# A change to a kernel

A Trainium2 kernel in raw Bass. Each change is traced through the code before it is run; then its result is given, and at the end why.

## The inputs

From the reference program:

~~~python
kernel_name = 'mk_perceiver_d4_seqx_r8_930c6c'
~~~

The reference program's inputs, by name, type and shape:

~~~text
x: float32 [32, 32, 128]
ctx_1024: float32 [32, 257, 128]
mask_SxS2_bk0: bool [32, 257]
L0_xattn_Wq_w: float32 [128, 128]
L0_xattn_Wq_b: float32 [128]
L0_xattn_Wkv_w: float32 [8, 128, 32]
L0_xattn_Wkv_b: float32 [8, 32]
L0_xattn_Wo_w: float32 [128, 128]
L0_xattn_Wo_b: float32 [128]
L0_attn_qkv_w: float32 [128, 384]
L0_attn_qkv_b: float32 [384]
L0_attn_out_w: float32 [128, 128]
L0_attn_out_b: float32 [128]
L0_ffn_rhs: float32 [128, 128]
L1_xattn_Wq: float32 [128, 128]
L1_xattn_Wkv: float32 [128, 256]
L1_attn_Wqk: float32 [128, 128]
L1_attn_bqk: float32 [128]
L1_attn_gamma: float32 [2, 128]
L1_attn_beta: float32 [2, 128]
L1_attn_Wv: float32 [128, 128]
L1_attn_bv: float32 [128]
L1_attn_rel_emb: float32 [32, 1]
L1_ffn_ln1_w: float32 [128]
L1_ffn_ln1_b: float32 [128]
L1_ffn_q_w: float32 [128, 128]
L1_ffn_q_b: float32 [128]
L1_ffn_k_w: float32 [128, 128]
L1_ffn_k_b: float32 [128]
L1_ffn_v_w: float32 [128, 128]
L1_ffn_v_b: float32 [128]
L1_ffn_o_w: float32 [128, 128]
L1_ffn_o_b: float32 [128]
L1_ffn_ln2_w: float32 [128]
L1_ffn_ln2_b: float32 [128]
L1_ffn_router_w: float32 [128, 16]
L1_ffn_fc1_w: float32 [16, 128, 512]
L1_ffn_fc1_b: float32 [16, 512]
L1_ffn_fc2_w: float32 [16, 512, 128]
L1_ffn_fc2_b: float32 [16, 128]
L2_xattn_W_ih: float32 [512, 256]
L2_xattn_W_hh: float32 [512, 128]
L2_xattn_b_ih: float32 [512]
L2_xattn_b_hh: float32 [512]
L2_xattn_Wq: float32 [128, 128]
L2_xattn_Wout: float32 [128, 256]
L2_xattn_b_out: float32 [128]
L2_attn_W_kv_down: float32 [128, 128]
L2_attn_W_k_up: float32 [128, 128]
L2_attn_W_v_up: float32 [128, 128]
L2_attn_W_q: float32 [128, 128]
L2_attn_W_q_rope: float32 [128, 32]
L2_attn_W_k_rope: float32 [128, 32]
L2_attn_W_o: float32 [128, 128]
L2_ffn_wq: float32 [128, 128]
L2_ffn_bq: float32 [128]
L2_ffn_wk: float32 [128, 128]
L2_ffn_bk: float32 [128]
L2_ffn_wv: float32 [128, 128]
L2_ffn_bv: float32 [128]
L2_ffn_wo: float32 [128, 128]
L2_ffn_bo: float32 [128]
L2_ffn_ln1_g: float32 [128]
L2_ffn_ln1_b: float32 [128]
L2_ffn_ln2_g: float32 [128]
L2_ffn_ln2_b: float32 [128]
L2_ffn_wr: float32 [128, 8]
L2_ffn_w1: float32 [8, 128, 512]
L2_ffn_b1: float32 [8, 512]
L2_ffn_w2: float32 [8, 512, 128]
L2_ffn_b2: float32 [8, 128]
L3_xattn_Wq: float32 [128, 128]
L3_xattn_bq: float32 [128]
L3_xattn_Wk: float32 [128, 128]
L3_xattn_bk: float32 [128]
L3_xattn_Wv: float32 [128, 128]
L3_xattn_bv: float32 [128]
L3_attn_Wq: float32 [128, 128]
L3_attn_Wk: float32 [128, 128]
L3_attn_Wv: float32 [128, 128]
L3_attn_Wo: float32 [128, 128]
L3_ffn_gate: float32 [128, 8]
L3_ffn_W1: float32 [8, 128, 256]
L3_ffn_b1: float32 [8, 256]
L3_ffn_W2: float32 [8, 256, 128]
L3_ffn_b2: float32 [8, 128]
~~~

## The kernel

This version passes the check below. Parts that the changes do not touch are left out, as marked.

~~~python
from contextlib import ExitStack
import numpy as np
import concourse.bass as bass
from concourse import mybir
F32 = mybir.dt.float32
BF16 = mybir.dt.bfloat16
ALU = mybir.AluOpType
ACT = mybir.ActivationFunctionType
AX = mybir.AxisListType
P = 128
D = 128
BATCH = 32
SEQ = 32
KEYS = 257
# ... lines 15 to 17 left out
BANK = 512
GROUP = BANK // P
GROUPS = TILES // GROUP
KCH = 86
# ... lines 22 to 30 left out
FIRST = 1
# ... lines 32 to 40 left out
        rows = 4 * dk
# ... lines 42 to 54 left out
    inv = (1.0 / 10000.0 ** (np.arange(0, 32, 2, dtype=np.float32) / 32)).astype(np.float32)
# ... lines 56 to 58 left out
    inv = (10000.0 ** (-np.arange(0, 8, 2, dtype=np.float32) / 8)).astype(np.float32)
# ... lines 60 to 142 left out
    rows = np.zeros((BATCH, 3 * KCH, D), np.float32)
    rows[:, :KEYS] = ctx
    return rows.reshape(BATCH, 3, KCH, D).transpose(2, 0, 1, 3)
class Env:
    def __init__(self, nc, stack):
        self.nc, self.stack, self.n, self.next_sem = nc, stack, 0, FIRST_SEM
    def sb(self, stack, name, shape, dt=F32):
        self.n += 1
        return stack.enter_context(self.nc.sbuf_tensor(f"{name}_{self.n}", shape, dt))
    def sem(self, stack, name):
        self.n += 1
        self.next_sem += 1
        return stack.enter_context(self.nc.semaphore(f"{name}_{self.n}", num=self.next_sem - 1))
# ... lines 156 to 162 left out
    def w(self, name):
        a, b = self.wcols[name]
        return self.W[:, a:b]
# ... lines 166 to 168 left out
    def bank(self, b, n=BANK):
        return self.PS[:, b, 0:n]
def head_start(env, semaphores):
    with env.nc.Block() as block:
        @block.sync
        def _(sp):
            for sem in semaphores:
                sp.sem_inc(sem, FIRST)
def keep_busy(env, n, bank=7):
    for _ in range(n):
        env.nc.tensor.matmul(env.bank(bank), env.c("ident"), env.C[:, 0:BANK], start=True, stop=True)
# ... lines 180 to 182 left out
def over(ap, axis, shape):
    return ap.unsqueeze(axis).broadcast_to(shape)
def norm_transpose(env, src, turned, keep=None, scale=None, shift=None, onward=None):
# ... lines 186 to 232 left out
                                        env.c("ident")).then_inc(tile_turned, 1)
# ... lines 234 to 253 left out
def self_attention(env, layer, R, qsrc, kvsrc, scale, causal=False, biases=True, rope=None, qk_rope=False):
# ... lines 255 to 258 left out
    spread, ident = env.c("spread8"), env.c("ident")
    PS = env.PS
    SCORES, TURNED, SUMS = ((0, 1), (2, 3)), (4, 5), (6, 7)
    UNITS = 2 * GROUPS
# ... lines 263 to 270 left out
        top = env.sb(s, "top", [P, UNITS, 2, GROUP, 4])
        inv = env.sb(s, "inv", [P, UNITS, 32])
# ... lines 273 to 286 left out
        S = {n: env.sem(s, n) for n in names}
# ... lines 288 to 359 left out
                def weigh(u):
                    g, half = u // 2, u % 2
                    if u == 0:
                        pe.wait_ge(S["act_values"], 1)
                        pe.wait_ge(S["dve_values"], 1)
                        pe.wait_ge(S["keys_ready"], 2)
                        pe.wait_ge(S["q_ready"], 2)
                    if u >= 2:
                        pe.wait_ge(S["att_ready"], u - 1)
                    for c in range(2):
                        pe.wait_ge(S["probsT_ready"], 2 * u + c + 1)
                        for t in range(GROUP):
                            at = (t * 2 + c) * 4 * E1
                            for b in range(PER_TILE):
                                last = nc.tensor.matmul(PS[32 * b:32 * b + 32, SUMS[half], at:at + 4 * E1],
                                                        probsT[:, u, c * GROUP + t, 32 * b:32 * b + 32],
                                                        v[:, b, g * GROUP + t, 2 * half + c, :, :], start=True, stop=True)
                    last.then_inc(S["weighed"], 1)
# ... lines 378 to 456 left out
                def exp(u):
                    act.wait_ge(S["shifted"], u + 1)
                    nc.scalar.activation(sc[:, u, :, :, :, :], sc[:, u, :, :, :, :], ACT.Exp, scale=scale
                                         ).then_inc(S["exped"], 1)
                def turned(u):
                    for c in range(2):
                        act.wait_ge(S["turned"], 2 * u + c + 1)
                        nc.scalar.copy(probsT[:, u, c * GROUP:(c + 1) * GROUP, :],
                                       PS[:, TURNED[c], :].rearrange("p (t r) -> p t r", t=GROUP)
                                       ).then_inc(S["probsT_ready"], 1)
# ... lines 467 to 548 left out
                    nc.vector.tensor_tensor(R[:, :, :], R[:, :, :], over(w("ob"), 1, [P, TILES, D]), ALU.add)
# ... lines 550 to 576 left out
def cross_attention(env, layer, X, ctxT, qT, dk, scale, biases):
    nc = env.nc
    env.stage()
    rows = 4 * dk
# ... lines 581 to 583 left out
    spread, own, fold, ident = env.c(f"spread{dk}"), env.c(f"own_head{dk}"), env.c("fold"), env.c("ident")
    PS = env.PS
    PADDED = 3 * KCH
    bank_of = lambda k, i: 4 * (k % 2) + i
    SUMS, INV, KEY, VALUE = 0, 1, 2, 3
# ... lines 589 to 593 left out
        probs = [env.sb(s, f"probs{y}", [P, n_c, PADDED]) for y in range(2)]
        probsT = [env.sb(s, f"probsT{y}", [KCH, n_c, 3, P]) for y in range(2)]
        ntop = [env.sb(s, f"minus_top{y}", [P, n_c]) for y in range(2)]
        total = [env.sb(s, f"total{y}", [P, n_c]) for y in range(2)]
        inv = [env.sb(s, f"inv{y}", [P, n_c]) for y in range(2)]
# ... lines 599 to 606 left out
        S = {n: env.sem(s, n) for n in names}
# ... lines 608 to 660 left out
                def weigh(k):
                    pe.wait_ge(S["dve_probsT"], (k + 1) * (n_c - 1))
                    pe.wait_ge(S["act_probsT"], k + 1)
                    for i in range(3):
                        for c in range(n_c):
                            last = nc.tensor.matmul(PS[row(c), bank_of(k, SUMS), 0:P], v[k % 2][:, i, row(c)],
                                                    probsT[k % 2][:, c, i, :], start=i == 0, stop=i == 2)
                    last.then_inc(S["weighed"], 1)
                    pe.wait_ge(S["inv_ready"], k + 1)
                    for c in range(n_c):
                        last = nc.tensor.matmul(PS[row(c), bank_of(k, INV), 0:SEQ], inv_own[k % 2][:, c, :], fold,
                                                start=True, stop=True)
                    last.then_inc(S["inv_turned"], 1)
# ... lines 674 to 702 left out
                def exp(k):
                    for c in range(n_c):
                        act.wait_ge(S["top_ready"], k * (n_c // 2) + c // 2 + 1)
                        nc.scalar.activation(probs[k % 2][:, c, 0:KEYS], PS[:, bank_of(k, c), 0:KEYS], ACT.Exp,
                                             bias=ntop[k % 2][:, c:c + 1], accum_out=total[k % 2][:, c:c + 1]
                                             ).then_inc(S["exped"], 1)
# ... lines 709 to 732 left out
                def turned(k, c):
                    dve.wait_ge(S["turned"], k * n_c + c + 1)
                    nc.vector.tensor_copy(probsT[k % 2][:, c, :, :],
                                          PS[0:KCH, bank_of(k, c), 0:3 * P].rearrange("p (i r) -> p i r", r=P)
                                          ).then_inc(S["dve_probsT"], 1)
# ... lines 738 to 766 left out
                    nc.vector.tensor_tensor(X[:, :, :], X[:, :, :], over(w("ob"), 1, [P, TILES, D]), ALU.add)
# ... lines 768 to 782 left out
def single_cross_attention(env, layer, X, ctxT, ctx_rows, rows_loaded, qT, mask, scale):
# ... lines 784 to 786 left out
    ident = env.c("ident")
    PS = env.PS
    SCORES, TURNED, SUMS, BACK, OUT = (0, 1), (2, 3), (4, 5), 6, 7
    Q, QB = (2, 3), 4
    PADDED = 3 * KCH
    with ExitStack() as s:
# ... lines 793 to 795 left out
        probs = [env.sb(s, f"probs{y}", [P, PADDED]) for y in range(2)]
        probsT = [env.sb(s, f"probsT{y}", [KCH, 3, P]) for y in range(2)]
        ntop = env.sb(s, "minus_top", [P, TILES])
        total = env.sb(s, "total", [P, TILES])
        inv = env.sb(s, "inv", [P, TILES])
        cx = [env.sb(s, f"ctx_sum{y}", [P, D]) for y in range(2)]
# ... lines 802 to 804 left out
        S = {n: env.sem(s, n) for n in names}
        with nc.Block() as block:
# ... lines 807 to 828 left out
                def weigh(t):
                    pe.wait_ge(S["probsT_ready"], t + 1)
                    if t == 0:
                        pe.wait_ge(S["qb_ready"], 1)
                        pe.wait_ge(rows_loaded, LOADED)
                    if t >= 2:
                        pe.wait_ge(S["cx_ready"], t - 1)
                    for i in range(3):
                        for j in range(PER_TILE):
                            r = slice(32 * j, 32 * j + 32)
                            last = nc.tensor.matmul(PS[r, SUMS[t % 2], 0:D], probsT[t % 2][:, i, r],
                                                    ctx_rows[:, t * PER_TILE + j, i, :], start=i == 0, stop=i == 2)
                    last.then_inc(S["weighed"], 1)
# ... lines 842 to 874 left out
                def exp(t):
                    act.wait_ge(S["top_ready"], t + 1)
                    if t >= 2:
                        act.wait_ge(S["turned"], t - 1)
                    nc.scalar.activation(probs[t % 2][:, :], sc[t % 2][:, :], ACT.Exp, bias=ntop[:, t:t + 1],
                                         accum_out=total[:, t:t + 1]).then_inc(S["exped"], 1)
# ... lines 881 to 903 left out
            def _(dve):
                def top(t):
                    dve.wait_ge(S["scored"], t + 1)
                    if t >= 2:
                        dve.wait_ge(S["exped"], t - 1)
                    nc.vector.scalar_tensor_tensor(sc[t % 2][:, 0:KEYS], PS[:, SCORES[t % 2], 0:KEYS], qb[:, t:t + 1],
                                                   mask[:, :], ALU.add, ALU.add).then_inc(S["biased"], 1)
                    dve.drain()
                    nc.vector.tensor_reduce(ntop[:, t:t + 1], sc[t % 2][:, 0:KEYS], AX.X, ALU.max, negate=True
                                            ).then_inc(S["top_ready"], 1)
                def turned(t):
                    dve.wait_ge(S["turned"], t + 1)
                    if t >= 2:
                        dve.wait_ge(S["weighed"], t - 1)
                    nc.vector.tensor_copy(probsT[t % 2][:, :, :],
                                          PS[0:KCH, TURNED[t % 2], 0:3 * P].rearrange("p (i r) -> p i r", r=P)
                                          ).then_inc(S["probsT_ready"], 1)
                    nc.vector.reciprocal(inv[:, t:t + 1], total[:, t:t + 1])
# ... lines 922 to 940 left out
def int8_matmul(env, X, z):
    nc = env.nc
    env.stage()
    PS = env.PS
    WT = env.w("L0f_T")
    ident = env.c("ident")
# ... lines 947 to 958 left out
        S = {n: env.sem(s, n) for n in names}
# ... lines 960 to 1017 left out
def laplacian_attention(env, X, zT, bias_in, bias_placed):
    nc = env.nc
    env.stage()
    PS = env.PS
    mu, std = float(np.sqrt(0.5)), float(np.sqrt(0.25 * np.pi))
    w = lambda n: env.w("L1a_" + n)
    SCORES, OUT = 4, (6, 7)
    blocks = [P, TILES, SEQ]
    with ExitStack() as s:
        bias = env.sb(s, "bias", [P, SEQ])
# ... lines 1028 to 1034 left out
        inv = env.sb(s, "inverse", blocks)
        cum = env.sb(s, "gelu", blocks)
        weights = env.sb(s, "weights_by_tile", [P, TILES, PER_TILE, SEQ])
        names = ("qk_projected", "qk_swished", "qk_ready", "v_projected", "v_biased", "v_ready", "scored", "sim_ready",
                 "gelu_ready", "weights_ready", "weighed")
        S = {n: env.sem(s, n) for n in names}
# ... lines 1041 to 1112 left out
def route(env, gates, gatesT, zT, router, n_experts, capacity, floor, factor, places=None):
    nc = env.nc
    env.stage()
    PS = env.PS
# ... lines 1117 to 1122 left out
        pr = env.sb(s, "probs", full)
# ... lines 1124 to 1126 left out
        S = {n: env.sem(s, n) for n in names}
# ... lines 1128 to 1220 left out
def experts(env, acc, zT, gates, gatesT, dram, b2, n_experts, hidden, func):
    nc = env.nc
    env.stage()
    PS = env.PS
    n_f = hidden // P
    cols = hidden + n_f * D + n_f
    units = 2 * n_f
    with ExitStack() as s:
# ... lines 1229 to 1232 left out
        S = {n: env.sem(s, n) for n in names}
        loaded = [env.sem(s, f"expert_loaded{i}") for i in range(2)]
        head_start(env, [S[n] for n in ("fc2_done", "hidden_ready", "added")])
        with nc.Block() as block:
# ... lines 1237 to 1245 left out
            def _(pe):
# ... lines 1247 to 1252 left out
                with pe.Fori(0, n_experts // 2) as i:
                    for x in range(2):
# ... lines 1255 to 1267 left out
                        for t in range(TILES):
# ... lines 1269 to 1272 left out
                            else:
                                pe.wait_ge(S["added"], FIRST + e * TILES)
# ... lines 1275 to 1280 left out
            def _(act):
                with act.Fori(0, n_experts // 2) as i:
                    for x in range(2):
                        e = i * 2 + x
                        act.wait_ge(loaded[x], i * 16 + 16)
                        act.wait_ge(S["fc2_done"], FIRST + i * 2 * TILES)
                        for u in range(units):
                            half, f = u // n_f, u % n_f
                            act.wait_ge(S["fc1_done"], e * units + u + 1)
                            nc.scalar.activation(h[x][:, f, half * BANK:(half + 1) * BANK], PS[:, u % 4, :], func,
                                                 bias=wt[x][:, hidden + n_f * D + f:hidden + n_f * D + f + 1]
                                                 ).then_inc(S["hidden_ready"], 1)
            @block.gpsimd
            def _(pool):
                with pool.Fori(0, n_experts // 2) as i:
                    for x in range(2):
                        pool.wait_ge(S["added"], FIRST + i * 2 * TILES)
# ... lines 1298 to 1300 left out
            def _(dve):
# ... lines 1302 to 1305 left out
                with dve.Fori(0, n_experts // 2) as i:
                    for x in range(2):
                        e = i * 2 + x
                        dve.wait_ge(S["gate_copied"], e + 1)
                        for t in range(TILES):
                            dve.wait_ge(S["fc2_done"], FIRST + e * TILES + t + 1)
# ... lines 1312 to 1314 left out
def dispatched_experts(env, acc, z, scale, shift, gates, gatesT, places, dram, b2, n_experts, hidden, func):
    nc = env.nc
    env.stage()
    PS = env.PS
    n_f = hidden // P
    cols = hidden + n_f * D + n_f
    XIN, Y, HIDDEN, BACK, OUT = 0, 1, 2, (3, 4), (5, 6)
    half_tiles = TILES // 2
    with ExitStack() as s:
# ... lines 1324 to 1327 left out
        h = env.sb(s, "hidden", [P, n_f, P])
# ... lines 1329 to 1333 left out
        S = {n: env.sem(s, n) for n in names}
        loaded = [env.sem(s, f"expert_loaded{i}") for i in range(2)]
        head_start(env, [S[n] for n in ("gated", "added")])
# ... lines 1337 to 1342 left out
        with nc.Block() as block:
# ... lines 1344 to 1352 left out
            def _(pe):
# ... lines 1354 to 1359 left out
                def turn(x):
                    for t in range(TILES):
                        last = nc.tensor.transpose(PS[:, BACK[t // half_tiles], t % half_tiles * P:(t % half_tiles + 1) * P],
                                                   slot_of[x][:, t, :], env.c("ident"))
                        if t % half_tiles == half_tiles - 1:
                            last.then_inc(S["turned"], 1)
# ... lines 1366 to 1372 left out
                def step(pair, e, x, after):
# ... lines 1374 to 1386 left out
                    pe.wait_ge(S["gated"], FIRST + e * 2)
# ... lines 1388 to 1403 left out
            def _(act):
                def arrive(e, x):
# ... lines 1406 to 1408 left out
                    act.wait_ge(S["turned"], e * 2 + 1)
                    nc.scalar.copy(slot_ofT[x][:, 0:BANK], env.bank(BACK[0])).then_inc(S["first_turned_copied"], 1)
                    act.wait_ge(S["fc1_done"], e + 1)
                    for f in range(n_f):
                        at = hidden + n_f * D + f
                        last = nc.scalar.activation(h[:, f, :], PS[:, HIDDEN, f * P:(f + 1) * P], func,
                                                    bias=wt[x][:, at:at + 1])
# ... lines 1416 to 1423 left out
            def _(dve):
                def know_slots(e, x):
                    mine = places[:, :, bass.ds(e, 1)] if not isinstance(e, int) else places[:, :, e:e + 1]
# ... lines 1427 to 1429 left out
                def second_back(e, x):
                    dve.wait_ge(S["turned"], e * 2 + 2)
                    nc.vector.tensor_copy(slot_ofT[x][:, BANK:2 * BANK], env.bank(BACK[1])
                                          ).then_inc(S["second_turned_copied"], 1)
                def step(pair, e, x, after):
# ... lines 1435 to 1440 left out
                    for half in range(2):
# ... lines 1442 to 1444 left out
                        dve.wait_ge(S["added"], FIRST + e * 2)
                        nc.vector.tensor_tensor(gated[half][:, :, :], env.bank(OUT[half]).rearrange("p (t d) -> p t d", d=D),
                                                gate.broadcast_to([P, half_tiles, D]), ALU.mult).then_inc(S["gated"], 1)
# ... lines 1448 to 1456 left out
            def _(pool):
                def step(pair, e, x, after):
                    for half in range(2):
                        mine = acc[:, half * half_tiles:(half + 1) * half_tiles, :]
                        pool.wait_ge(S["gated"], FIRST + e * 2 + half + 1)
                        nc.gpsimd.tensor_tensor(mine, mine, gated[half][:, :, :], ALU.add).then_inc(S["added"], 1)
# ... lines 1463 to 1468 left out
            for o in others:
                nc.vector.tensor_tensor(X[:, :, :], X[:, :, :], o[:, :, :], ALU.add)
                dve.drain()
def context_lstm(env, X, zT, ctxT):
    nc = env.nc
    env.stage()
    PS = env.PS
    w = lambda n: env.w("L2x_" + n)
# ... lines 1477 to 1519 stand in the diff
                nc.vector.tensor_scalar(w_h[:, 0:3 * P], w("hh")[:, 0:3 * P], 0.25, None, ALU.mult)
                nc.vector.tensor_scalar(w_h[:, 3 * P:4 * P], w("hh")[:, 3 * P:4 * P], 0.5, None, ALU.mult)
                nc.vector.tensor_scalar(w_a[:, 0:3 * P], w("iha")[:, 0:3 * P], 0.5, None, ALU.mult)
                nc.vector.tensor_copy(w_a[:, 3 * P:4 * P], w("iha")[:, 3 * P:4 * P])
                nc.vector.tensor_scalar(w_o[:, :], w("oh"), 0.5, None, ALU.mult)
# ... lines 1525 to 1540 stand in the diff
                    dve.wait_ge(S["rows_done"], n + 1)
# ... lines 1542 to 1548 stand in the diff
                    for b in (2 * n, 2 * n + 1):
                        if b >= 3:
                            pe.wait_ge(S["keys_ready"], b - 2)
                        nc.tensor.matmul(PS[:, b % 3, 0:KEYS], w("q"), ctxT[:, b, :], start=True, stop=True
                                         ).then_inc(S["keys_done"], 1)
                    if n >= 2:
                        pe.wait_ge(S["rows_ready"], n)
                    for x in range(4):
                        last = nc.tensor.matmul(PS[:, 6 + n % 2, x * D:(x + 1) * D],
# ... lines 1558 to 1566 stand in the diff
                    for half in range(2):
                        n = 2 * i + half
                        if n >= 3:
                            pe.wait_ge(S["gx_ready"], n - 2)
                        nc.tensor.matmul(PS[:, n % 3, :], w("ihx")[:, i * P:(i + 1) * P],
                                         zT[:, half * BANK:(half + 1) * BANK], start=True, stop=True
                                         ).then_inc(S["gx_done"], 1)
            @block.scalar
            def _(act):
                for b in range(BATCH):
                    act.wait_ge(S["keys_done"], b + 1)
                    nc.scalar.activation(keysT[:, b, :], PS[:, b % 3, 0:KEYS], ACT.Copy, scale=0.5
                                         ).then_inc(S["keys_ready"], 1)
                act.wait_ge(S["weights_ready"], 1)
                for i in range(4):
                    for half in range(2):
                        n = 2 * i + half
                        b = slice(half * BATCH // 2, (half + 1) * BATCH // 2)
                        act.wait_ge(S["gx_done"], n + 1)
                        nc.scalar.activation(gx[:, 0:SEQ, i, b].rearrange("p t b -> p b t"),
# ... lines 1587 to 1592 stand in the diff
                def by_columns(bank, cols, lhsT, rhs, start, stop):
                    for c in range(4):
# ... lines 1595 to 1743 stand in the diff
                flat = outs[:, :, :].rearrange("p b t -> p (b t)")
                for t in range(TILES):
                    last = nc.tensor.transpose(PS[:, 6 + t // 4, (t % 4) * P:(t % 4 + 1) * P],
                                               flat[:, t * P:(t + 1) * P], ident)
                last.then_inc(S["outs_turned"], 1)
            @block.vector
            def _(dve):
# ... lines 1751 to 1753 left out
def perceiver(nc, dram, wcols, ccols, x_in, out):
    with ExitStack() as top:
        env = Env(nc, top)
        env.wcols, env.ccols = wcols, ccols
        env.W = env.sb(top, "weights", [P, dram["weights"].shape[1]])
        env.C = env.sb(top, "constants", [P, dram["constants"].shape[1]])
        env.PS = top.enter_context(nc.psum_tensor("banks", [P, 8, BANK], F32))
        X = env.sb(top, "X", [P, TILES, D])
        zT = env.sb(top, "zT", [P, TOKENS])
        ctx_flat = env.sb(top, "ctxT", [P, BATCH * KEYS + 1])
        ctxT = ctx_flat[:, 0:BATCH * KEYS].rearrange("p (b k) -> p b k", k=KEYS)
        mask_in = env.sb(top, "mask_words", [P, KEYS, 2], mybir.dt.int32)
        mask = env.sb(top, "mask", [P, KEYS])
        env.same_place = env.sb(top, "same_place", [P, P], BF16)
        env.later = env.sb(top, "later_masked", [P, SEQ], BF16)
        env.v_own = env.sb(top, "v_own", [P, PER_TILE, TILES, 4, 4, E1])
# ... lines 1770 to 1774 left out
        x_loaded, ctx_loaded, rest_loaded, rows_loaded, buckets_loaded, bias_summed, bias_copied, \
            bias_stored, bias_placed, stored = (
            top.enter_context(nc.semaphore(n))
            for n in ("x_loaded", "ctx_loaded", "rest_loaded", "rows_loaded", "buckets_loaded", "bias_summed",
                      "bias_copied", "bias_stored", "bias_placed", "stored"))
        with nc.Block() as block:
            @block.sync
            def _(sp):
# ... lines 1783 to 1785 left out
                sp.dma_start(env.W[:, 0:first], dram["weights"][:, 0:first]).then_inc(x_loaded, 16)
                sp.dma_start(ctxT, dram["ctxT"]).then_inc(ctx_loaded, 16)
                sp.dma_start(env.W[:, first:], dram["weights"][:, first:]).then_inc(rest_loaded, 16)
# ... lines 1789 to 1852 left out
        def mixture(layer, n, hidden, capacity, func, scale, causal):
            eps = float(np.finfo(np.float32).eps)
            with ExitStack() as s:
                Y = env.sb(s, "Y", [P, TILES, D])
                acc = env.sb(s, "acc", [P, TILES, D])
                gates = env.sb(s, "gates", [P, TILES, n])
# ... lines 1859 to 1892 left out
        def level3():
            norm_transpose(env, X, zT)
            self_attention(env, "L3a_", X, zT, zT, 8 ** -0.5, causal=True, biases=False, rope="pair")
            with ExitStack() as s:
                acc = env.sb(s, "acc", [P, TILES, D])
                gates = env.sb(s, "gates", [P, TILES, 8])
# ... lines 1899 to 1910 left out
def kernel(**inputs):
# ... lines 1912 to 1914 left out
    weights, tables = packed_weights(inputs), constants()
# ... lines 1916 to 1920 left out
        return where, np.concatenate(list(parts.values()), axis=1)
    wcols, weights = columns(weights)
    ccols, tables = columns(tables)
    ctx = np.asarray(inputs["ctx_1024"])
    ctxT, ctx_rows = ctx.transpose(2, 0, 1), chunked_rows(ctx)
# ... lines 1926 to 1940 left out
~~~

## The check

Each version is built for the chip and then run in the instruction-level simulator with its race detector on. The run must end, and the outputs must be finite and agree with the reference within bounds. A version can fail by a data race, a semaphore race, a deadlock, NaN or inf, wrong values, a read of memory that it has not written, or a refusal by the build. The simulator fills memory that was never written with NaN and refuses most reads of bytes that still belong to an earlier tile.

## Change 1, to the kernel above

~~~diff
--- before.py
+++ after.py
@@ -1477,43 +1477,42 @@
     ident = env.c("ident")
     own_row = env.c("own_row").rearrange("p (i m) -> p i m", i=8)
     batch_of_row = env.c("batch_of_row")
-    GATES, CTX, OUT = (0, 7), 5, 6
-    TURNED, SCORES = (1, 2), (3, 4)
-    HALF = 4
+    GATES, CTX, SCORES, OUT, TURNED = (0, 7), (5, 1), (3, 4), 6, 2
+    HALF, OWN = 4, BATCH // 2
     with ExitStack() as s:
         keysT = env.sb(s, "scored_ctxT", [P, BATCH, KEYS])
         rows = env.sb(s, "projected_ctx", [P, BATCH, 2, D])
-        lastrow = env.sb(s, "projected_ctx_last", [P, D])
-        gx = env.sb(s, "gates_of_x", [P, SEQ + 1, 4, BATCH])
+        lastrow = [env.sb(s, f"projected_ctx_last{x}", [P, D]) for x in range(2)]
+        gx = env.sb(s, "gates_of_x", [P, SEQ, 4, BATCH])
         w_a = env.sb(s, "w_attn", [P, 4 * P])
         w_h = env.sb(s, "w_hidden", [P, 4 * P])
         w_o = env.sb(s, "w_out_hidden", [P, P])
         gb = env.sb(s, "gate_bias", [P, 4])
         outs = env.sb(s, "outs", [P, BATCH, SEQ])
-        attn = env.sb(s, "attn", [P, BATCH])
-        h2 = env.sb(s, "h2", [P, BATCH])
-        c2 = env.sb(s, "c2", [P, BATCH])
-        gt = env.sb(s, "gates_tanh", [P, 4, BATCH])
-        u = env.sb(s, "in_part", [P, BATCH])
-        f = env.sb(s, "kept_part", [P, BATCH])
-        tc = env.sb(s, "tanh_c", [P, BATCH])
-        gate_spread = env.sb(s, "out_gate_spread", [P, 4, 8, 8])
-        hbd = env.sb(s, "h_spread", [P, 4, 8, 8])
+        outs_by_half = outs[:, :, :].rearrange("p (j x i) t -> p j x i t", x=2, i=HALF)
+        h2 = [env.sb(s, f"h2{x}", [P, OWN]) for x in range(2)]
+        c2 = [env.sb(s, f"c2{x}", [P, OWN]) for x in range(2)]
+        gt = [env.sb(s, f"gates_tanh{x}", [P, 4, OWN]) for x in range(2)]
+        u = [env.sb(s, f"in_part{x}", [P, OWN]) for x in range(2)]
+        f = [env.sb(s, f"kept_part{x}", [P, OWN]) for x in range(2)]
+        tc = [env.sb(s, f"tanh_c{x}", [P, OWN]) for x in range(2)]
+        gate_spread = [env.sb(s, f"out_gate_spread{x}", [P, 4, HALF, HALF]) for x in range(2)]
+        hbd = [env.sb(s, f"h_spread{x}", [P, 4, HALF, HALF]) for x in range(2)]
         ntop = [env.sb(s, f"minus_top{x}", [P, 1]) for x in range(2)]
         total = [env.sb(s, f"total{x}", [P, 1]) for x in range(2)]
         inv = [env.sb(s, f"inv{x}", [P, 1]) for x in range(2)]
         probs = [env.sb(s, f"probs{x}", [P, KEYS]) for x in range(2)]
-        pT = [env.sb(s, f"probsT_spread{x}", [P, 2, 4, HALF, 8]) for x in range(2)]
-        share = env.sb(s, "inv_of_row", [P, 4, 8])
-        in_half = [env.sb(s, f"row_in_half{x}", [P, 1]) for x in range(2)]
-        last_prob = [env.sb(s, f"last_prob{x}", [P, 1]) for x in range(2)]
-        cx = env.sb(s, "ctx_sum", [P, D])
+        pT = [env.sb(s, f"probsT_spread{x}", [P, 2, 4, HALF, HALF]) for x in range(2)]
+        share = [env.sb(s, f"inv_of_row{x}", [P, 4, HALF]) for x in range(2)]
+        cx = [env.sb(s, f"ctx_sum{x}", [P, D]) for x in range(2)]
+        turner = env.sb(s, "turner", [P, 4, HALF, HALF])
+        mine = env.sb(s, "own_column", [P, 4, HALF, HALF])
+        row_of = batch_of_row.rearrange("p (j i) -> p j i", i=8)[:, :, 0:HALF]
         names = ("weights_ready", "gx_done", "gx_ready", "keys_done", "keys_ready", "rows_done", "rows_ready",
                  "gates_done", "tanh_ready", "c_ready", "tanh_c_ready", "h_ready", "h_spread", "scored",
                  "top_ready", "exped", "turned", "pT_ready", "summed", "cx_ready",
                  "out_done", "attn_ready", "outs_turned")
         S = {n: env.sem(s, n) for n in names}
-        head_start(env, [S["attn_ready"]])
         with nc.Block() as block:
             @block.vector
             def _(dve):
@@ -1525,16 +1524,16 @@
                 nc.vector.tensor_tensor(gb[:, :], w("bih"), w("bhh"), ALU.add)
                 dve.drain()
                 nc.vector.tensor_scalar(gb[:, 0:3], gb[:, 0:3], 0.5, None, ALU.mult).then_inc(S["weights_ready"], 1)
+                nc.vector.tensor_copy(mine[:, :, :, :], over(own_row[:, 0:HALF, 0:HALF], 1, [P, 4, HALF, HALF]))
+                dve.drain()
+                nc.vector.tensor_tensor(turner[:, :, :, :], row_of.unsqueeze(3).broadcast_to([P, 4, HALF, HALF]),
+                                        mine[:, :, :, :], ALU.mult)
                 for x in range(2):
-                    of_half = batch_of_row.rearrange("p (j i) -> p j i", i=8)[:, :, HALF * x:HALF * (x + 1)]
-                    nc.vector.tensor_reduce(in_half[x][:, :], of_half, AX.XY, ALU.add)
-                nc.vector.memset(attn[:, :], 0.0)
-                nc.vector.memset(h2[:, :], 0.0)
-                nc.vector.memset(c2[:, :], 0.0)
-                nc.vector.memset(gx[:, SEQ, :, :], 0.0)
+                    nc.vector.memset(h2[x][:, :], 0.0)
+                    nc.vector.memset(c2[x][:, :], 0.0)
                 nc.vector.memset(PS[:, SCORES[0], :], 0.0)
                 nc.vector.memset(PS[:, SCORES[1], :], 0.0)
-                nc.vector.memset(PS[:, CTX, :], 0.0)
+                nc.vector.memset(PS[:, CTX[0], :], 0.0)
                 dve.drain()
                 dve.sem_inc(S["rows_ready"], 1)
                 for n in range(BATCH // 2):
@@ -1542,7 +1541,8 @@
                     nc.vector.tensor_copy(rows[:, 2 * n:2 * n + 2, :, :].rearrange("p b c d -> p (b c d)"),
                                           PS[:, 6 + n % 2, :]).then_inc(S["rows_ready"], 1)
                 dve.wait_ge(S["rows_done"], BATCH // 2 + 1)
-                nc.vector.tensor_copy(lastrow[:, :], PS[:, CTX, 0:D])
+                for x in range(2):
+                    nc.vector.tensor_copy(lastrow[x][:, :], PS[:, CTX[0], x * D:(x + 1) * D])
             @block.tensor
             def _(pe):
                 for n in range(BATCH // 2):
@@ -1558,9 +1558,11 @@
                                                 ctxT[:, 2 * n + x // 2, x % 2 * P:(x % 2 + 1) * P], w("oc"),
                                                 start=True, stop=True)
                     last.then_inc(S["rows_done"], 1)
-                for j in range(4):
-                    last = nc.tensor.matmul(PS[32 * j:32 * j + 8, CTX, 0:D], ctxT[:, 8 * j:8 * j + 8, KEYS - 1],
-                                            w("oc"), start=True, stop=True)
+                for x in range(2):
+                    for j in range(4):
+                        b = 8 * j + HALF * x
+                        last = nc.tensor.matmul(PS[32 * j:32 * j + HALF, CTX[0], x * D:(x + 1) * D],
+                                                ctxT[:, b:b + HALF, KEYS - 1], w("oc"), start=True, stop=True)
                 last.then_inc(S["rows_done"], 1)
                 pe.wait_ge(S["keys_ready"], BATCH)
                 for i in range(4):
@@ -1587,6 +1589,8 @@
                                              PS[:, n % 3, :].rearrange("p (b t) -> p b t", t=SEQ), ACT.Identity,
                                              bias=gb[:, i:i + 1], scale=0.5 if i < 3 else 1.0
                                              ).then_inc(S["gx_ready"], 1)
+        def nth(t, x):
+            return 2 * t + x + 1
         with nc.Block() as block:
             @block.tensor
             def _(pe):
@@ -1595,149 +1599,168 @@
                         r = slice(32 * c, 32 * c + 32)
                         last = nc.tensor.matmul(PS[r, bank, cols], lhsT[:, r], rhs, start=start, stop=stop)
                     return last
-                def gates_of_x(t, bank):
-                    nc.tensor.matmul(PS[:, bank, 0:4 * BATCH], ident,
-                                     gx[:, bass.ds(t, 1), :, :].rearrange("p o g b -> p (o g b)"),
-                                     start=True, stop=False)
-                def gates_of(weights, state, i, bank, last=False):
-                    return by_columns(bank, slice(i * BATCH, (i + 1) * BATCH), weights[:, i * P:(i + 1) * P],
-                                      state[:, :], False, last)
+                def gates_of(weights, state, x, stop):
+                    for i in range(4):
+                        last = by_columns(GATES[x], slice(i * OWN, (i + 1) * OWN), weights[:, i * P:(i + 1) * P], state,
+                                          False, stop and i == 3)
+                    return last
+                def gates_of_x(t, x):
+                    of_step = gx[:, t, :, :].rearrange("p g (j x i) -> p g j x i", x=2, i=HALF)[:, :, :, x, :]
+                    nc.tensor.matmul(PS[:, GATES[x], 0:4 * OWN], ident, of_step, start=True, stop=False)
+                def of_hidden(t, x):
+                    pe.wait_ge(S["h_ready"], nth(t, x))
+                    by_columns(OUT, slice(x * OWN, (x + 1) * OWN), w_o[:, :], h2[x][:, :], True, False)
+                    if t + 1 < SEQ:
+                        gates_of_x(t + 1, x)
+                        gates_of(w_h, h2[x][:, :], x, False)
+                def out(t, x):
+                    pe.wait_ge(S["cx_ready"], nth(t, x))
+                    by_columns(OUT, slice(x * OWN, (x + 1) * OWN), cx[x][:, :],
+                               share[x][:, :, :].rearrange("p j i -> p (j i)"), False, True
+                               ).then_inc(S["out_done"], 1)
+                def gates_of_attn(t, x):
+                    if t < SEQ:
+                        pe.wait_ge(S["attn_ready"], nth(t - 1, x))
+                        gates_of(w_a, outs_by_half[:, :, x, :, t - 1], x, True).then_inc(S["gates_done"], 1)
                 def score(x, i):
                     for j in range(4):
-                        last = nc.tensor.matmul(PS[32 * j:32 * j + 8, SCORES[x], 0:KEYS], hbd[:, j, HALF * x + i, :],
+                        last = nc.tensor.matmul(PS[32 * j:32 * j + HALF, SCORES[x], 0:KEYS], hbd[x][:, j, i, :],
                                                 keysT[:, 8 * j + HALF * x + i, :], start=i == 0, stop=i == HALF - 1)
                     return last
-                def turn_probs(x):
+                def turn_probs(t, x):
+                    pe.wait_ge(S["exped"], nth(t, x))
                     for c in range(2):
-                        last = nc.tensor.transpose(PS[:, TURNED[x], c * P:(c + 1) * P],
-                                                   probs[x][:, c * P:(c + 1) * P], ident)
+                        last = nc.tensor.matmul(PS[:, TURNED, c * 4 * OWN:(c + 1) * 4 * OWN],
+                                                probs[x][:, c * P:(c + 1) * P],
+                                                turner[:, :, :, :].rearrange("p j i m -> p (j i m)"), start=True, stop=True)
+                    last.then_inc(S["turned"], 1)
+                def weigh(x, n):
+                    c, i = n // HALF, n % HALF
+                    for j in range(4):
+                        last = nc.tensor.matmul(PS[32 * j:32 * j + HALF, CTX[x], 0:D], pT[x][:, c, j, i, :],
+                                                rows[:, 8 * j + HALF * x + i, c, :], start=n == 0, stop=n == 2 * HALF - 1)
                     return last
-                def weigh(x, c, i):
-                    for j in range(4):
-                        last = nc.tensor.matmul(PS[32 * j:32 * j + 8, CTX, 0:D], pT[x][:, c, j, i, :],
-                                                rows[:, 8 * j + HALF * x + i, c, :],
-                                                start=x + i + c == 0, stop=x * c * i == HALF - 1)
-                    return last
-                gates_of_x(0, GATES[0])
-                for i in range(4):
-                    gates_of(w_h, h2, i, GATES[0])
-                for t, (now, then) in enumerate((GATES, GATES[::-1]) * (SEQ // 2)):
-                    pe.wait_ge(S["attn_ready"], FIRST + t)
-                    for i in range(4):
-                        last = gates_of(w_a, attn, i, now, last=i == 3)
-                    last.then_inc(S["gates_done"], 1)
-                    gates_of_x(t + 1, then)
-                    nc.tensor.matmul(PS[:, TURNED[0], :], ident, zT[:, 0:BANK],
-                                     start=True, stop=True)
-                    pe.wait_ge(S["h_spread"], t * 2 + 1)
+                for x in range(2):
+                    gates_of_x(0, x)
+                    gates_of(w_h, h2[x][:, :], x, True).then_inc(S["gates_done"], 1)
+                for t in range(SEQ):
+                    pe.wait_ge(S["h_spread"], nth(t, 0))
                     for i in range(HALF):
                         last = score(0, i)
                     last.then_inc(S["scored"], 1)
-                    pe.wait_ge(S["h_spread"], t * 2 + 2)
+                    pe.wait_ge(S["h_spread"], nth(t, 1))
                     for i in range(HALF - 1):
                         score(1, i)
-                    pe.wait_ge(S["exped"], t * 2 + 1)
-                    turn_probs(0).then_inc(S["turned"], 1)
+                    turn_probs(t, 0)
                     score(1, HALF - 1).then_inc(S["scored"], 1)
-                    pe.wait_ge(S["pT_ready"], t * 4 + 1)
-                    for i in range(HALF):
-                        weigh(0, 0, i)
-                    pe.wait_ge(S["pT_ready"], t * 4 + 2)
-                    for i in range(HALF // 2):
-                        weigh(0, 1, i)
-                    pe.wait_ge(S["exped"], t * 2 + 2)
-                    turn_probs(1).then_inc(S["turned"], 1)
-                    for i in range(HALF // 2, HALF):
-                        weigh(0, 1, i)
-                    for c in range(2):
-                        pe.wait_ge(S["pT_ready"], t * 4 + 2 + c + 1)
-                        for i in range(HALF):
-                            last = weigh(1, c, i)
+                    of_hidden(t, 0)
+                    pe.wait_ge(S["pT_ready"], nth(t, 0))
+                    for n in range(5):
+                        weigh(0, n)
+                    turn_probs(t, 1)
+                    for n in range(5, 2 * HALF):
+                        last = weigh(0, n)
                     last.then_inc(S["summed"], 1)
-                    pe.wait_ge(S["h_ready"], t + 1)
-                    by_columns(OUT, slice(0, BATCH), w_o[:, :], h2[:, :], True, False)
-                    gates_of(w_h, h2, 0, then)
-                    pe.wait_ge(S["cx_ready"], t + 1)
-                    by_columns(OUT, slice(0, BATCH), cx[:, :], share[:, :, :].rearrange("p j i -> p (j i)"),
-                               False, True).then_inc(S["out_done"], 1)
-                    for i in range(1, 4):
-                        gates_of(w_h, h2, i, then)
-                nc.tensor.matmul(PS[:, GATES[0], 0:1], ident, gx[:, SEQ, 0, 0:1], start=False, stop=True)
+                    pe.wait_ge(S["pT_ready"], nth(t, 1))
+                    for n in range(4):
+                        weigh(1, n)
+                    out(t, 0)
+                    for n in range(4, 7):
+                        weigh(1, n)
+                    gates_of_attn(t + 1, 0)
+                    weigh(1, 7).then_inc(S["summed"], 1)
+                    of_hidden(t, 1)
+                    out(t, 1)
+                    nc.tensor.matmul(PS[:, TURNED, 0:2 * P], ident, zT[:, 0:2 * P], start=True, stop=True)
+                    gates_of_attn(t + 1, 1)
             @block.scalar
             def _(act):
-                for t, now in enumerate(GATES * (SEQ // 2)):
-                    act.wait_ge(S["gates_done"], t + 1)
-                    nc.scalar.activation(gt[:, :, :].rearrange("p g b -> p (g b)"), PS[:, now, 0:4 * BATCH], ACT.Tanh
-                                         ).then_inc(S["tanh_ready"], 1)
-                    act.wait_ge(S["c_ready"], t + 1)
-                    nc.scalar.activation(tc[:, :], c2[:, :], ACT.Tanh, scale=0.5).then_inc(S["tanh_c_ready"], 1)
-                    for x in range(2):
-                        act.wait_ge(S["top_ready"], t * 2 + x + 1)
-                        nc.scalar.activation(probs[x][:, :], PS[:, SCORES[x], 0:KEYS], ACT.Exp, bias=ntop[x][:, :],
-                                             accum_out=total[x][:, :]).then_inc(S["exped"], 1)
-                    act.wait_ge(S["out_done"], t + 1)
-                    nc.scalar.activation(attn[:, :], PS[:, OUT, 0:BATCH], ACT.Tanh, bias=w("ob")
+                def gates(t, x):
+                    if t < SEQ:
+                        act.wait_ge(S["gates_done"], nth(t, x))
+                        nc.scalar.activation(gt[x][:, :, :].rearrange("p g b -> p (g b)"), PS[:, GATES[x], 0:4 * OWN],
+                                             ACT.Tanh).then_inc(S["tanh_ready"], 1)
+                def cell(t, x):
+                    if t < SEQ:
+                        act.wait_ge(S["c_ready"], nth(t, x))
+                        nc.scalar.activation(tc[x][:, :], c2[x][:, :], ACT.Tanh, scale=0.5).then_inc(S["tanh_c_ready"], 1)
+                def exp(t, x):
+                    act.wait_ge(S["top_ready"], nth(t, x))
+                    nc.scalar.activation(probs[x][:, :], PS[:, SCORES[x], 0:KEYS], ACT.Exp, bias=ntop[x][:, :],
+                                         accum_out=total[x][:, :]).then_inc(S["exped"], 1)
+                def out(t, x):
+                    act.wait_ge(S["out_done"], nth(t, x))
+                    nc.scalar.activation(outs_by_half[:, :, x, :, t], PS[:, OUT, x * OWN:(x + 1) * OWN]
+                                         .rearrange("p (j i) -> p j i", i=HALF), ACT.Tanh, bias=w("ob")
                                          ).then_inc(S["attn_ready"], 1)
-                    act.drain()
-                    nc.scalar.copy(outs[:, :, bass.ds(t, 1)].rearrange("p b o -> p (b o)"), attn[:, :])
+                gates(0, 0)
+                cell(0, 0)
+                gates(0, 1)
+                cell(0, 1)
+                for t in range(SEQ):
+                    exp(t, 0)
+                    exp(t, 1)
+                    out(t, 0)
+                    gates(t + 1, 0)
+                    cell(t + 1, 0)
+                    out(t, 1)
+                    gates(t + 1, 1)
+                    cell(t + 1, 1)
             @block.vector
             def _(dve):
-                def by_row(values):
-                    return values.rearrange("p (j i) -> p j i", i=8)
-                def spread_probs(x, c):
-                    cols = PS[:, TURNED[x], c * P:(c + 1) * P].rearrange("p (j i) -> p j i", i=32)
-                    mine = own_row[:, HALF * x:HALF * (x + 1), :]
-                    return nc.vector.tensor_tensor(pT[x][:, c, :, :, :], cols[:, :, HALF * x:HALF * (x + 1)]
-                                                   .unsqueeze(3).broadcast_to([P, 4, HALF, 8]),
-                                                   over(mine, 1, [P, 4, HALF, 8]), ALU.mult)
-                def top(x):
-                    return nc.vector.tensor_reduce(ntop[x][:, :], PS[:, SCORES[x], 0:KEYS], AX.X, ALU.max, negate=True)
-                def shares(dve, x):
+                def cell(t, x):
+                    if t < SEQ:
+                        dve.wait_ge(S["tanh_ready"], nth(t, x))
+                        nc.vector.scalar_tensor_tensor(u[x][:, :], gt[x][:, 0, :], 1.0, gt[x][:, 3, :], ALU.add, ALU.mult)
+                        nc.vector.scalar_tensor_tensor(f[x][:, :], gt[x][:, 1, :], 1.0, c2[x][:, :], ALU.add, ALU.mult)
+                        dve.drain()
+                        nc.vector.scalar_tensor_tensor(c2[x][:, :], f[x][:, :], 0.5, u[x][:, :], ALU.mult, ALU.add
+                                                       ).then_inc(S["c_ready"], 1)
+                        nc.vector.scalar_tensor_tensor(gate_spread[x][:, :, :, :].rearrange("p j i m -> p (j i) m"),
+                                                       gt[x][:, 2, :].unsqueeze(2).broadcast_to([P, OWN, HALF]), 1.0,
+                                                       mine[:, :, :, :].rearrange("p j i m -> p (j i) m"),
+                                                       ALU.add, ALU.mult)
+                def hidden(t, x):
+                    if t < SEQ:
+                        dve.drain()
+                        dve.wait_ge(S["tanh_c_ready"], nth(t, x))
+                        nc.vector.tensor_tensor(hbd[x][:, :, :, :], gate_spread[x][:, :, :, :],
+                                                tc[x][:, :].rearrange("p (j i) -> p j i", i=HALF).unsqueeze(3)
+                                                .broadcast_to([P, 4, HALF, HALF]), ALU.mult).then_inc(S["h_spread"], 1)
+                        nc.vector.scalar_tensor_tensor(h2[x][:, :], gt[x][:, 2, :], 1.0, tc[x][:, :], ALU.add, ALU.mult
+                                                       ).then_inc(S["h_ready"], 1)
+                def top(t, x):
+                    dve.wait_ge(S["scored"], nth(t, x))
+                    nc.vector.tensor_reduce(ntop[x][:, :], PS[:, SCORES[x], 0:KEYS], AX.X, ALU.max, negate=True
+                                            ).then_inc(S["top_ready"], 1)
+                def turned(t, x):
+                    dve.wait_ge(S["turned"], nth(t, x))
+                    nc.vector.tensor_copy(pT[x][:, :, :, :, :].rearrange("p c j i m -> p (c j i m)"),
+                                          PS[:, TURNED, 0:8 * OWN]).then_inc(S["pT_ready"], 1)
+                def shares(x):
                     nc.vector.reciprocal(inv[x][:, :], total[x][:, :])
                     dve.drain()
-                    i = slice(HALF * x, HALF * (x + 1))
-                    of_row = batch_of_row.rearrange("p (j i) -> p j i", i=8)[:, :, i]
-                    nc.vector.tensor_scalar(share[:, :, i], of_row, inv[x][:, :], None, ALU.mult)
+                    nc.vector.tensor_scalar(share[x][:, :, :], row_of, inv[x][:, :], None, ALU.mult)
+                def ctx_sum(t, x):
+                    dve.wait_ge(S["summed"], nth(t, x))
+                    nc.vector.scalar_tensor_tensor(cx[x][:, :], lastrow[x][:, :], probs[x][:, KEYS - 1:KEYS],
+                                                   PS[:, CTX[x], 0:D], ALU.mult, ALU.add).then_inc(S["cx_ready"], 1)
+                nc.vector.memset(PS[:, CTX[1], :], 0.0)
+                cell(0, 0)
+                hidden(0, 0)
                 for t in range(SEQ):
-                    dve.wait_ge(S["tanh_ready"], t + 1)
-                    nc.vector.scalar_tensor_tensor(u[:, :], gt[:, 0, :], 1.0, gt[:, 3, :], ALU.add, ALU.mult)
-                    nc.vector.scalar_tensor_tensor(f[:, :], gt[:, 1, :], 1.0, c2[:, :], ALU.add, ALU.mult)
-                    dve.drain()
-                    nc.vector.scalar_tensor_tensor(c2[:, :], f[:, :], 0.5, u[:, :], ALU.mult, ALU.add
-                                                   ).then_inc(S["c_ready"], 1)
-                    nc.vector.scalar_tensor_tensor(gate_spread[:, :, :, :], by_row(gt[:, 2, :]).unsqueeze(3)
-                                                   .broadcast_to([P, 4, 8, 8]), 1.0,
-                                                   over(own_row, 1, [P, 4, 8, 8]), ALU.add, ALU.mult)
-                    dve.drain()
-                    dve.wait_ge(S["tanh_c_ready"], t + 1)
-                    for x in range(2):
-                        i = slice(HALF * x, HALF * (x + 1))
-                        nc.vector.tensor_tensor(hbd[:, :, i, :], gate_spread[:, :, i, :],
-                                                by_row(tc[:, :])[:, :, i].unsqueeze(3)
-                                                .broadcast_to([P, 4, HALF, 8]), ALU.mult
-                                                ).then_inc(S["h_spread"], 1)
-                    nc.vector.scalar_tensor_tensor(h2[:, :], gt[:, 2, :], 1.0, tc[:, :], ALU.add, ALU.mult
-                                                   ).then_inc(S["h_ready"], 1)
-                    dve.wait_ge(S["scored"], t * 2 + 1)
-                    top(0).then_inc(S["top_ready"], 1)
-                    dve.wait_ge(S["turned"], t * 2 + 1)
-                    for c in range(2):
-                        spread_probs(0, c).then_inc(S["pT_ready"], 1)
-                    dve.wait_ge(S["scored"], t * 2 + 2)
-                    top(1).then_inc(S["top_ready"], 1)
-                    shares(dve, 0)
-                    nc.vector.tensor_tensor(last_prob[0][:, :], probs[0][:, KEYS - 1:KEYS], in_half[0][:, :],
-                                            ALU.mult)
-                    dve.wait_ge(S["turned"], t * 2 + 2)
-                    for c in range(2):
-                        spread_probs(1, c).then_inc(S["pT_ready"], 1)
-                    shares(dve, 1)
-                    nc.vector.scalar_tensor_tensor(last_prob[1][:, :], probs[1][:, KEYS - 1:KEYS], in_half[1][:, :],
-                                                   last_prob[0][:, :], ALU.mult, ALU.add)
-                    dve.drain()
-                    dve.wait_ge(S["summed"], t + 1)
-                    nc.vector.scalar_tensor_tensor(cx[:, :], lastrow[:, :], last_prob[1][:, :], PS[:, CTX, 0:D],
-                                                   ALU.mult, ALU.add).then_inc(S["cx_ready"], 1)
+                    cell(t, 1)
+                    hidden(t, 1)
+                    top(t, 0)
+                    turned(t, 0)
+                    top(t, 1)
+                    shares(0)
+                    turned(t, 1)
+                    shares(1)
+                    ctx_sum(t, 0)
+                    cell(t + 1, 0)
+                    ctx_sum(t, 1)
+                    hidden(t + 1, 0)
         with nc.Block() as block:
             @block.tensor
             def _(pe):
~~~

### Trace

1. Hunks in order.
 - Constants: GATES (0,7), CTX (5,1), SCORES (3,4), OUT 6, TURNED 2, OWN 16.
 - Buffers: state, gates, `share`, `cx`, `lastrow`, `hbd` and `pT` split per half x; new `turner`, `mine`, `outs_by_half`, `row_of`; `attn`, `in_half`, `last_prob` and the `attn_ready` head start removed; `gx` loses its extra step.
 - First vector block: builds `mine` and `turner`, zeroes h2/c2 and banks 3, 4, 5, and copies `lastrow[x]`.
 - First tensor block: last-row matmuls, 4 rows per quadrant, columns 0:256 of bank 5.
 - Second block: PE, ACT and DVE rewritten as two interleaved halves, every wait being `nth(t, x)` = 2t+x+1.

2. New names: who writes them first? `mine` is copied from `own_row`, drained, then read for `turner`; PE reads `turner` in the next Block. h2 and c2 are memset in the first Block. `lastrow[x]` follows the `rows_done` wait of 17. Bank 5 is zeroed beforehand, so rows 4 to 31 of each quadrant read 0. Bank 1 gets `nc.vector.memset(PS[:, CTX[1], :], 0.0)` at the head of the second DVE program; the first PE write to it follows `pT_ready` 2, a later DVE instruction with drains between.

3. Space: `lastrow` and `cx` each gain 512 B; `pT` loses 1 KiB, `hbd` and `gate_spread` lose 512 B each, `gx` loses 512 B. The small `mine` and `turner` add 512 B together. No net growth.

4. Is the arithmetic preserved? Batch 8j+4x+i sits on row 32j+i of half x. `turner[p,j,i,m]` = row_of times own_row, so the turn matmul yields probs[32j+i, k] in column (j,i,m) only for i=m. Its output is 2×64 columns, and `pT[x]` is 2·4·4·4 = 128 columns, a match. Unused rows have score 0, exp 1, sum 257, all finite, and are masked by zeros in `turner`, `row_of` and `lastrow`.

5. Shapes: `of_step` is 4×4×4 = 64 columns against `0:4 * OWN`. The passing self-attention also uses a multi-dimensional moving operand with a flat output. `outs_by_half[:, :, x, :, t]` is 4×4, matching the rearranged OUT slice. Operand forms look legal.

6. Accumulation groups. GATES[x] has its own bank: x part starts, then w_h, then w_a; no other start enters it. OUT holds two groups in one bank, columns 0:16 and 16:32. PE order is `of_hidden(t, 0)`, `out(t, 0)`, `of_hidden(t, 1)`, `out(t, 1)`; the second start comes after the first group's last add, so clearing the bank's bits costs nothing. CTX and SCORES have one bank per half. `weigh` starts at n=0 and ends at n=7.

7. Deadlock, t=0. `gates_done` 1 → tanh 1 → c 1 → tanh_c 1 → h_spread 1; half 1 reaches 2 likewise. PE scores half 0 (scored 1) → top 1 → exped 1 → turned 1 → pT 1 → summed 1. DVE reaches `top(0,1)` after `turned(0,0)`; PE has issued `score(1,3)` after the turn, so scored is 2. `turn_probs(0,1)` waits for exped 2, then pT 2. `ctx_sum(0,0)` gives cx 1, `out(0,0)` gives out_done 1, attn_ready 1, gates_done 3. DVE `cell(1,0)` needs tanh_ready 3, which precedes PE's wait for cx 2. No cycle. Middle trip t=10: waits 21 and 22, same order. At t=31 the next-step helpers return, except `of_hidden` and `out`, which still run.

8. Reuse of buffers. pT[0] at t+1 follows `turned` of t+1, after all of step t's weighs. h2[0] is rewritten after tanh_c(t+1,0), which follows PE's w_h reads through gates_done. gt[x] is rewritten after gates_done(t+1,x), behind h_ready(t,x). cx[0] is rewritten after summed(t+1,0), behind `out(t,0)`. TURNED's second half and the filler matmul each follow the matching pT_ready. `share[1]` at t=31 precedes two more DVE instructions before its cx_ready; VectorE is strict FIFO and the passing expert code also signals a group on its last instruction. These close.

9. OUT bank 6: can ACT read half 0 while PE writes half 1? ACT does `act.wait_ge(S["out_done"], nth(t, x))` and reads `PS[:, OUT, 0:16]`. PE next touches bank 6 in `of_hidden(t, 1)`, columns 16:32, all four quadrants. For t=0, between them stands `gates_of_attn(1, 0)`, which waits `attn_ready` ≥ nth(0,0) = 1, the read's completion. For t=10 it waits 21. Ordered.

10. At t=31 the call is `gates_of_attn(32, 0)`, and `if t < SEQ:` is false, so its wait for 63 vanishes. PE goes from `out(31, 0)` through weigh(1,4..6), weigh(1,7), then `of_hidden(31, 1)`. Its only wait there is `h_ready` 64, met by DVE before step 31's scores. The write `by_columns(OUT, slice(16, 32), ...)` is thus not ordered with ACT's read of columns 0:16.

11. Does another wait order them? `out(31, 1)` waits cx_ready 64, from DVE after summed 64; neither passes through ACT's `out(31,0)`, and this comes after the first half-1 write anyway. The bytes are disjoint, but the Trainium skill's page "PSUM — Partial Sum Buffer" says a TensorE write and a ScalarE read in one bank and quadrant collide even at disjoint columns, and that guarding is by bank. About sixteen weigh matmuls lie between, so actual overlap may be absent; nothing orders the pair.

12. The mirror pair: ACT `out(t,1)` reading 16:32 against PE `of_hidden(t+1,0)`. `gates_of_attn(t+1, 1)` waits nth(t,1) first, and after t=31 the Block ends. Closed.

13. Weighing: deadlock, semaphores, values and initialisation all close. One fault remains, the unordered bank-6 pair at the last step. It is certain as a missing order, but its detection rests on bank granularity rather than bytes, and on order rather than elapsed time. The forecast is a race by PSUM bank conflict, with a pass as the close alternative.

Verdict before the run: it fails with a data race (chance of passing: 42 in 100).

### Result

The version failed with a data race.

~~~text
PsumBankConflict: PSUM bank conflict (core 0): PE WRITE(banks) and the earlier Activation READ(banks) both use PSUM bank 6, partitions 0-31, and nothing orders them: the earlier instruction is Activation instruction #797 and engine PE is only synchronized with Activation instructions through #796.
Prior Instruction I-14518 : ACT Activation wait:S[out_done_416]>=63 out=[dt.float32@outs_363_set+31:[[1024, 128], [256, 4], [32, 4]]] in=[dt.float32@banks_set+3072:[[4096, 128], [1, 16]], dt.float32@weights_1_set+5826:[[8261, 128], [1, 1]], 1, 0] func=ActivationFunctionType.Tanh  update:S[attn_ready_417]++1
Current Instruction I-13997 :  PE Matmult wait:S[h_ready_407]>=64 out=[dt.float32@banks_set+3088:[[4096, 32], [1, 16]]] in=[dt.float32@h21_365_set:[[16, 128], [1, 16]], dt.float32@w_out_hidden_361_set:[[128, 128], [1, 32]]] start_tensor_calc=True stop_tensor_calc=False tile_size=(128, 32) tile_position=(0, 0) 
~~~

## Trying a fix

Step 10 found this: the ACT read waits `out_done` 63 and the PE write at 3088 waits only `h_ready` 64, at t=31. `gates_of_attn` must keep its `attn_ready` wait when its matmuls are skipped; there one line guards both halves.

~~~diff
--- before.py
+++ after.py
@@ -1620,6 +1620,6 @@
                                ).then_inc(S["out_done"], 1)
                 def gates_of_attn(t, x):
+                    pe.wait_ge(S["attn_ready"], nth(t - 1, x))
                     if t < SEQ:
-                        pe.wait_ge(S["attn_ready"], nth(t - 1, x))
                         gates_of(w_a, outs_by_half[:, :, x, :, t - 1], x, True).then_inc(S["gates_done"], 1)
                 def score(x, i):
~~~

At t=31 PE now waits for `attn_ready` 63 before `of_hidden(31, 1)`, so the ACT read of bank 6 completes first. `out(31, 0)` has already been issued by PE and ACT needs nothing later, so 63 is reachable; the final wait for 64 likewise follows `out(31, 1)`. Earlier steps are unchanged. No space is added. The remaining risk is a wrong value or a fault in a later block that the stop hid. Chance of passing: 88 in 100.

The patched version passed the check.

The run confirms the cure in the simulator; the patched version was not run on a chip. The wait for 63 stands before `weigh(1, 7)`, so at t=31 that weigh can no longer overlap ACT's read; a wait at the head of `of_hidden(31, 1)` would keep it. On "guards both halves": half 1 needed no guard at t=31, since the Block ends there, and its wait for 64 is surplus.

## Why change 1 failed

The rule that decides the case is in the Trainium skill's page "PSUM — Partial Sum Buffer": a TensorE write and a ScalarE read in one bank and quadrant collide even at disjoint columns.

Before the change both products into `OUT` preceded the single `out_done` of a trip. PE next wrote that bank after the next trip's `attn_ready` wait, and the last trip had no later write to it in the Block. With two halves, the last trip has one. On a chip a collision would raise an error and can corrupt the read.

The trace in hindsight. Step 10 decided it, with step 9 showing that `attn_ready` orders the trips before the last; step 11 correctly applied the bank rule to disjoint columns.

Step 10 is false in "met by DVE before step 31's scores": PE starts half 0's scores at `h_spread` 63, while `hidden(31, 1)` raises `h_ready` to 64 later. On DVE it precedes `top(31, 0)`.

Step 8's "two more DVE instructions before its cx_ready" holds only if `ctx_sum(31, 1)`, which carries that increment, is counted; `ctx_sum(31, 0)` alone lies between. The step's appeal to the expert code is no evidence for VectorE: the printed group there that signals on its last instruction, `turn`, is on TensorE, and the increment of the ScalarE loop is left out.

Step 1 is wrong to list `pT` among the buffers that the change splits: it was already one per half, and only its last dimension shrinks from 8 to 4.

The message settles step 13's doubt about detection. The patched version's pass agrees with the trace finding no other failure in the check.

To carry over. When a loop is split into interleaved halves sharing a PSUM bank, check the last trip for waits skipped along with guarded next-step work, and compare accesses by bank and quadrant rather than by columns.
